# Edge network stage: segment sums of both record slots as plain fp32 matmuls, without the high/low split of the hidden rows

A Trainium2 kernel in raw Bass, reviewed for correctness before it was run.

## The reference

~~~python
import numpy as np
import jax
import jax.numpy as jnp
def _softmax(x, axis=-1):
    return jax.nn.softmax(x, axis=axis)
def _gelu(x):
    return jax.nn.gelu(x, approximate=True)
def _silu(x):
    return jax.nn.silu(x)
def _sigmoid(x):
    return jax.nn.sigmoid(x)
def _layernorm(x, axis=-1, eps=1e-05):
    m = jnp.mean(x, axis=axis, keepdims=True)
    v = jnp.var(x, axis=axis, keepdims=True)
    return (x - m) / jnp.sqrt(v + eps)
def _scatter_add(tgt, idx, src, axis=0):
    return tgt.at[idx].add(src)
def _segment_sum(src, seg, n):
    return jax.ops.segment_sum(src, seg, n)
kernel_name = 'mk_gnn_ffn_d2_gnn_r32_13c8d6'
def setup_inputs(seed: int=0):
    np.random.seed(seed)
    _w = jnp.asarray
    def _rec_inputs():
        import jax
        import jax.numpy as jnp
        _gk = jax.random.key(seed)
        x = -0.0006008 + 1.001 * jax.random.normal(jax.random.fold_in(_gk, 1), (3125, 256), jnp.float32)
        _s = jax.random.randint(jax.random.fold_in(_gk, 2), (25000,), 0, 3125, jnp.int32)
        _d = jax.random.randint(jax.random.fold_in(_gk, 3), (25000,), 0, 3125, jnp.int32)
        _loop = jnp.arange(3125, dtype=jnp.int32)
        src = jnp.concatenate([_s, _d, _loop])
        dst = jnp.concatenate([_d, _s, _loop])
        _o = jnp.argsort(dst, stable=True)
        src = src[_o]
        dst = dst[_o]
        edge_attr_16 = 0.000130101 + 1.00012 * jax.random.normal(jax.random.fold_in(_gk, 11), (53125, 16), jnp.float32)
        return (x, src, dst, edge_attr_16)
    x, src, dst, edge_attr_16 = _rec_inputs()
    def _L0_gnn_setup():
        import jax, jax.numpy as jnp
        import numpy as np
        N, NODE_DIM, EDGE_DIM, HIDDEN, E = (10000, 256, 16, 512, 10000)
        key = jax.random.key(seed)
        ks = jax.random.split(key, 12)
        def lin(kw, kb, fan_in, fan_out):
            bound = 1.0 / np.sqrt(fan_in)
            W = jax.random.uniform(kw, (fan_in, fan_out), jnp.float32, -bound, bound)
            b = jax.random.uniform(kb, (fan_out,), jnp.float32, -bound, bound)
            return (W, b)
        node_features = jax.random.normal(ks[0], (N, NODE_DIM), jnp.float32)
        edge_index = jax.random.randint(ks[1], (2, E), 0, N, jnp.int32)
        edge_features = jax.random.normal(ks[2], (E, EDGE_DIM), jnp.float32)
        mW1, mb1 = lin(ks[3], ks[4], 2 * NODE_DIM + EDGE_DIM, HIDDEN)
        mW2, mb2 = lin(ks[5], ks[6], HIDDEN, NODE_DIM)
        uW1, ub1 = lin(ks[7], ks[8], 2 * NODE_DIM, HIDDEN)
        uW2, ub2 = lin(ks[9], ks[10], HIDDEN, NODE_DIM)
        return {'node_features': node_features, 'edge_index': edge_index, 'edge_features': edge_features, 'mW1': mW1, 'mb1': mb1, 'mW2': mW2, 'mb2': mb2, 'uW1': uW1, 'ub1': ub1, 'uW2': uW2, 'ub2': ub2}
    _L0_gnn_all = _L0_gnn_setup()
    _L0_gnn_in = {k: v for k, v in _L0_gnn_all.items() if k in ('mW1', 'mb1', 'mW2', 'mb2', 'uW1', 'ub1', 'uW2', 'ub2')}
    del _L0_gnn_all
    def _L0_ffn_setup():
        import jax, jax.numpy as jnp
        import numpy as np
        B, A = (128, 8)
        IN, OUT = (256, 256)
        SH1, SH2 = (256, 128)
        EH1, EH2 = (128, 64)
        E, TOPK = (4, 2)
        def _shared_mlp(x, W1, b1, W2, b2, W3, b3):
            h = jax.nn.relu(x @ W1 + b1)
            h = jax.nn.relu(h @ W2 + b2)
            return h @ W3 + b3
        def _experts_mlp(x, eW1, eb1, eW2, eb2, eW3, eb3):
            h = jax.nn.relu(jnp.einsum('baf,efh->ebah', x, eW1) + eb1[:, None, None, :])
            h = jax.nn.relu(jnp.einsum('ebah,ehg->ebag', h, eW2) + eb2[:, None, None, :])
            o = jnp.einsum('ebag,ego->ebao', h, eW3) + eb3[:, None, None, :]
            return jnp.moveaxis(o, 0, -1)
        key = jax.random.key(seed)
        ks = jax.random.split(key, 16)
        s = 0.05
        return {'x': jax.random.normal(ks[0], (B, A, IN), jnp.float32), 'sW1': jax.random.normal(ks[1], (IN, SH1), jnp.float32) * s, 'sb1': jnp.zeros((SH1,), jnp.float32), 'sW2': jax.random.normal(ks[2], (SH1, SH2), jnp.float32) * s, 'sb2': jnp.zeros((SH2,), jnp.float32), 'sW3': jax.random.normal(ks[3], (SH2, OUT), jnp.float32) * s, 'sb3': jnp.zeros((OUT,), jnp.float32), 'eW1': jax.random.normal(ks[4], (E, IN, EH1), jnp.float32) * s, 'eb1': jnp.zeros((E, EH1), jnp.float32), 'eW2': jax.random.normal(ks[5], (E, EH1, EH2), jnp.float32) * s, 'eb2': jnp.zeros((E, EH2), jnp.float32), 'eW3': jax.random.normal(ks[6], (E, EH2, OUT), jnp.float32) * s, 'eb3': jnp.zeros((E, OUT), jnp.float32), 'gW': jax.random.normal(ks[7], (IN, E), jnp.float32) * s, 'gb': jnp.zeros((E,), jnp.float32)}
    _L0_ffn_all = _L0_ffn_setup()
    _L0_ffn_in = {k: v for k, v in _L0_ffn_all.items() if k in ('sW1', 'sb1', 'sW2', 'sb2', 'sW3', 'sb3', 'eW1', 'eb1', 'eW2', 'eb2', 'eW3', 'eb3', 'gW', 'gb')}
    del _L0_ffn_all
    def _L1_gnn_setup():
        import jax, jax.numpy as jnp
        import numpy as np
        N_NODES = 3125
        N_EDGES = 100000
        D_IN = 256
        D_HID = 256
        D_OUT = 256
        def _sage_conv(x, src, tgt, W_l, b_l, W_r):
            n = x.shape[0]
            msgs = x[src]
            agg = jax.ops.segment_sum(msgs, tgt, num_segments=n)
            deg = jax.ops.segment_sum(jnp.ones((src.shape[0],), x.dtype), tgt, num_segments=n)
            agg = agg / jnp.maximum(deg, 1.0)[:, None]
            return agg @ W_l + b_l + x @ W_r
        key = jax.random.key(seed)
        ks = jax.random.split(key, 8)
        x = jax.random.normal(ks[0], (N_NODES, D_IN), dtype=jnp.float32)
        edge_index = jax.random.randint(ks[1], (2, N_EDGES), 0, N_NODES, dtype=jnp.int64)
        s1 = 1.0 / np.sqrt(D_IN)
        s2 = 1.0 / np.sqrt(D_HID)
        return {'x': x, 'edge_index': edge_index, 'W_l1': jax.random.uniform(ks[2], (D_IN, D_HID), jnp.float32, -s1, s1), 'b1': jnp.zeros((D_HID,), jnp.float32), 'W_r1': jax.random.uniform(ks[3], (D_IN, D_HID), jnp.float32, -s1, s1), 'W_l2': jax.random.uniform(ks[4], (D_HID, D_OUT), jnp.float32, -s2, s2), 'b2': jnp.zeros((D_OUT,), jnp.float32), 'W_r2': jax.random.uniform(ks[5], (D_HID, D_OUT), jnp.float32, -s2, s2)}
    _L1_gnn_all = _L1_gnn_setup()
    _L1_gnn_in = {k: v for k, v in _L1_gnn_all.items() if k in ('W_l1', 'b1', 'W_r1', 'W_l2', 'b2', 'W_r2')}
    del _L1_gnn_all
    def _L1_ffn_setup():
        import jax, jax.numpy as jnp
        import numpy as np
        B, S, D = (8, 128, 256)
        H = 4 * D
        CAPACITY = 0.5
        key = jax.random.key(seed)
        ks = jax.random.split(key, 6)
        x = jax.random.normal(ks[0], (B, S, D), dtype=jnp.float32)
        attention_mask = jnp.zeros((B, 1, 1, S), dtype=jnp.float32)
        wr = jax.random.normal(ks[1], (D, 1), dtype=jnp.float32) * 0.02
        br = jnp.zeros((1,), dtype=jnp.float32)
        w1 = jax.random.normal(ks[2], (D, H), dtype=jnp.float32) * 0.02
        b1 = jnp.zeros((H,), dtype=jnp.float32)
        w2 = jax.random.normal(ks[3], (H, D), dtype=jnp.float32) * 0.02
        b2 = jnp.zeros((D,), dtype=jnp.float32)
        return {'x': x, 'attention_mask': attention_mask, 'wr': wr, 'br': br, 'w1': w1, 'b1': b1, 'w2': w2, 'b2': b2}
    _L1_ffn_all = _L1_ffn_setup()
    _L1_ffn_in = {k: v for k, v in _L1_ffn_all.items() if k in ('attention_mask', 'wr', 'br', 'w1', 'b1', 'w2', 'b2')}
    del _L1_ffn_all
    return {'x': x, 'src': src, 'dst': dst, 'edge_attr_16': edge_attr_16, 'L0_gnn_mW1': _L0_gnn_in['mW1'], 'L0_gnn_mb1': _L0_gnn_in['mb1'], 'L0_gnn_mW2': _L0_gnn_in['mW2'], 'L0_gnn_mb2': _L0_gnn_in['mb2'], 'L0_gnn_uW1': _L0_gnn_in['uW1'], 'L0_gnn_ub1': _L0_gnn_in['ub1'], 'L0_gnn_uW2': _L0_gnn_in['uW2'], 'L0_gnn_ub2': _L0_gnn_in['ub2'], 'L0_ffn_sW1': _L0_ffn_in['sW1'], 'L0_ffn_sb1': _L0_ffn_in['sb1'], 'L0_ffn_sW2': _L0_ffn_in['sW2'], 'L0_ffn_sb2': _L0_ffn_in['sb2'], 'L0_ffn_sW3': _L0_ffn_in['sW3'], 'L0_ffn_sb3': _L0_ffn_in['sb3'], 'L0_ffn_eW1': _L0_ffn_in['eW1'], 'L0_ffn_eb1': _L0_ffn_in['eb1'], 'L0_ffn_eW2': _L0_ffn_in['eW2'], 'L0_ffn_eb2': _L0_ffn_in['eb2'], 'L0_ffn_eW3': _L0_ffn_in['eW3'], 'L0_ffn_eb3': _L0_ffn_in['eb3'], 'L0_ffn_gW': _L0_ffn_in['gW'], 'L0_ffn_gb': _L0_ffn_in['gb'], 'L1_gnn_W_l1': _L1_gnn_in['W_l1'], 'L1_gnn_b1': _L1_gnn_in['b1'], 'L1_gnn_W_r1': _L1_gnn_in['W_r1'], 'L1_gnn_W_l2': _L1_gnn_in['W_l2'], 'L1_gnn_b2': _L1_gnn_in['b2'], 'L1_gnn_W_r2': _L1_gnn_in['W_r2'], 'L1_ffn_attention_mask': _L1_ffn_in['attention_mask'], 'L1_ffn_wr': _L1_ffn_in['wr'], 'L1_ffn_br': _L1_ffn_in['br'], 'L1_ffn_w1': _L1_ffn_in['w1'], 'L1_ffn_b1': _L1_ffn_in['b1'], 'L1_ffn_w2': _L1_ffn_in['w2'], 'L1_ffn_b2': _L1_ffn_in['b2']}
def reference(x, src, dst, edge_attr_16, L0_gnn_mW1, L0_gnn_mb1, L0_gnn_mW2, L0_gnn_mb2, L0_gnn_uW1, L0_gnn_ub1, L0_gnn_uW2, L0_gnn_ub2, L0_ffn_sW1, L0_ffn_sb1, L0_ffn_sW2, L0_ffn_sb2, L0_ffn_sW3, L0_ffn_sb3, L0_ffn_eW1, L0_ffn_eb1, L0_ffn_eW2, L0_ffn_eb2, L0_ffn_eW3, L0_ffn_eb3, L0_ffn_gW, L0_ffn_gb, L1_gnn_W_l1, L1_gnn_b1, L1_gnn_W_r1, L1_gnn_W_l2, L1_gnn_b2, L1_gnn_W_r2, L1_ffn_attention_mask, L1_ffn_wr, L1_ffn_br, L1_ffn_w1, L1_ffn_b1, L1_ffn_w2, L1_ffn_b2):
    import jax
    import jax.numpy as jnp
    def _L0_gnn_ref(node_features, edge_index, edge_features, mW1, mb1, mW2, mb2, uW1, ub1, uW2, ub2):
        import jax, jax.numpy as jnp
        import numpy as np
        N, NODE_DIM, EDGE_DIM, HIDDEN, E = (10000, 256, 16, 512, 10000)
        i_idx = edge_index[0]
        j_idx = edge_index[1]
        node_i = node_features[i_idx]
        node_j = node_features[j_idx]
        msg_input = jnp.concatenate([node_i, node_j, edge_features], axis=-1)
        h = jax.nn.relu(msg_input @ mW1 + mb1)
        messages = h @ mW2 + mb2
        aggregated = jax.ops.segment_sum(messages, i_idx, num_segments=node_features.shape[0])
        update_input = jnp.concatenate([node_features, aggregated], axis=-1)
        u = jax.nn.relu(update_input @ uW1 + ub1)
        updated = u @ uW2 + ub2
        return node_features + updated
    def _L0_ffn_ref(x, sW1, sb1, sW2, sb2, sW3, sb3, eW1, eb1, eW2, eb2, eW3, eb3, gW, gb):
        import jax, jax.numpy as jnp
        import numpy as np
        B, A = (128, 8)
        IN, OUT = (256, 256)
        SH1, SH2 = (256, 128)
        EH1, EH2 = (128, 64)
        E, TOPK = (4, 2)
        def _shared_mlp(x, W1, b1, W2, b2, W3, b3):
            h = jax.nn.relu(x @ W1 + b1)
            h = jax.nn.relu(h @ W2 + b2)
            return h @ W3 + b3
        def _experts_mlp(x, eW1, eb1, eW2, eb2, eW3, eb3):
            h = jax.nn.relu(jnp.einsum('baf,efh->ebah', x, eW1) + eb1[:, None, None, :])
            h = jax.nn.relu(jnp.einsum('ebah,ehg->ebag', h, eW2) + eb2[:, None, None, :])
            o = jnp.einsum('ebag,ego->ebao', h, eW3) + eb3[:, None, None, :]
            return jnp.moveaxis(o, 0, -1)
        all_out = _experts_mlp(x, eW1, eb1, eW2, eb2, eW3, eb3)
        shared = _shared_mlp(x, sW1, sb1, sW2, sb2, sW3, sb3)
        gates = jax.nn.softmax(x @ gW + gb, axis=-1)
        topv, topi = jax.lax.top_k(gates, TOPK)
        topw = jax.nn.softmax(topv, axis=-1)
        sel = jnp.take_along_axis(all_out, topi[:, :, None, :], axis=-1)
        gated = jnp.sum(sel * topw[:, :, None, :], axis=-1)
        return shared + gated
    def _L1_gnn_ref(x, edge_index, W_l1, b1, W_r1, W_l2, b2, W_r2):
        import jax, jax.numpy as jnp
        import numpy as np
        N_NODES = 3125
        N_EDGES = 100000
        D_IN = 256
        D_HID = 256
        D_OUT = 256
        def _sage_conv(x, src, tgt, W_l, b_l, W_r):
            n = x.shape[0]
            msgs = x[src]
            agg = jax.ops.segment_sum(msgs, tgt, num_segments=n)
            deg = jax.ops.segment_sum(jnp.ones((src.shape[0],), x.dtype), tgt, num_segments=n)
            agg = agg / jnp.maximum(deg, 1.0)[:, None]
            return agg @ W_l + b_l + x @ W_r
        src, tgt = (edge_index[0], edge_index[1])
        h = jax.nn.relu(_sage_conv(x, src, tgt, W_l1, b1, W_r1))
        logits = _sage_conv(h, src, tgt, W_l2, b2, W_r2)
        return logits
    def _L1_ffn_ref(x, attention_mask, wr, br, w1, b1, w2, b2):
        import jax, jax.numpy as jnp
        import numpy as np
        B, S, D = (8, 128, 256)
        H = 4 * D
        CAPACITY = 0.5
        b, s, d = x.shape
        weights = (jnp.einsum('bsd,do->bso', x, wr) + br)[..., 0]
        k = max(1, int(CAPACITY * s))
        kk = k - 1 if k > 1 else 1
        _, idx = jax.lax.top_k(weights, k)
        sel_idx = idx[:, :kk]
        sel = jnp.take_along_axis(x, sel_idx[:, :, None], axis=1)
        h = jax.nn.gelu(jnp.einsum('bkd,dh->bkh', sel, w1) + b1)
        y = jnp.einsum('bkh,hd->bkd', h, w2) + b2
        w_sel = jnp.take_along_axis(weights, sel_idx, axis=1)
        y = y * w_sel[..., None]
        batch_idx = jnp.arange(b)[:, None]
        processed = jnp.zeros_like(x).at[batch_idx, sel_idx].set(y)
        return processed + x
    edge_index = jnp.stack([src, dst])
    x = x + _L0_gnn_ref(_layernorm(x, axis=-1), edge_index, edge_attr_16, L0_gnn_mW1, L0_gnn_mb1, L0_gnn_mW2, L0_gnn_mb2, L0_gnn_uW1, L0_gnn_ub1, L0_gnn_uW2, L0_gnn_ub2)
    x = x + _L0_ffn_ref(_layernorm(x, axis=-1)[None], L0_ffn_sW1, L0_ffn_sb1, L0_ffn_sW2, L0_ffn_sb2, L0_ffn_sW3, L0_ffn_sb3, L0_ffn_eW1, L0_ffn_eb1, L0_ffn_eW2, L0_ffn_eb2, L0_ffn_eW3, L0_ffn_eb3, L0_ffn_gW, L0_ffn_gb)[0]
    x = x + _L1_gnn_ref(_layernorm(x, axis=-1), edge_index, L1_gnn_W_l1, L1_gnn_b1, L1_gnn_W_r1, L1_gnn_W_l2, L1_gnn_b2, L1_gnn_W_r2)
    x = x + _L1_ffn_ref(_layernorm(x, axis=-1)[None], L1_ffn_attention_mask, L1_ffn_wr, L1_ffn_br, L1_ffn_w1, L1_ffn_b1, L1_ffn_w2, L1_ffn_b2)[0]
    return x
_drawn_inputs = setup_inputs
def setup_inputs(seed=0):
    import zlib
    import numpy as np
    out = dict(_drawn_inputs(seed))
    spreads = {'L0_ffn_sb1': (0.0, 0.8),
     'L0_ffn_sb2': (0.0, 0.394),
     'L0_ffn_sb3': (0.0, 0.1),
     'L0_ffn_eb1': (0.0, 0.8),
     'L0_ffn_eb2': (0.0, 0.8),
     'L0_ffn_eb3': (0.0, 0.1),
     'L0_ffn_gb': (0.0, 0.701),
     'L1_gnn_b1': (0.0, 0.339),
     'L1_gnn_b2': (0.0, 0.1),
     'L1_ffn_b1': (0.0, 0.8),
     'L1_ffn_b2': (0.0, 0.8)}
    factors = {'edge_attr_16': 4.216,
     'L0_gnn_mb1': 5.108,
     'L0_gnn_ub1': 8.0,
     'L0_gnn_ub2': 4.384,
     'L0_ffn_eW1': 2.753,
     'L1_ffn_wr': 5.375,
     'L1_ffn_w1': 8.0,
     'L1_ffn_w2': 8.0}
    for name, (base, spread) in spreads.items():
        noise = np.random.default_rng([zlib.crc32(name.encode()), seed]).standard_normal(out[name].shape)
        drawn = base * np.exp(spread * noise) if base else spread * noise
        out[name] = jnp.asarray(drawn.astype(out[name].dtype))
    for name, factor in factors.items():
        out[name] = (out[name] * factor).astype(out[name].dtype)
    return out
~~~

## The kernel before

This version passed the check below.

Parts that the change does not touch are left out, as marked.

~~~python
from contextlib import ExitStack
import concourse.bass as bass
from concourse import mybir
ALU = mybir.AluOpType
ACT = mybir.ActivationFunctionType
AX = mybir.AxisListType
F32 = mybir.dt.float32
F32R = mybir.dt.float32r
F16 = mybir.dt.float16
BF16 = mybir.dt.bfloat16
I32 = mybir.dt.int32
U32 = mybir.dt.uint32
I16 = mybir.dt.int16
P = 128
N_NODES = 3125
D = 256
KD = D // P
HID = 512
KH = HID // P
N_EDGES = 53125
EDGE_DIM = 16
NT = -(-N_NODES // P)
NPAD = NT * P
EC = -(-N_EDGES // P)
EPAD = EC * P
GROUP = 2 * P
NG = (N_EDGES + NT * (GROUP - 1)) // GROUP
NSLOT = NG * GROUP
NCOL = 2 * NG
REC = 2 + 2 * EDGE_DIM
CH = 5
NCH = NT // CH
EPS = 1e-5
HB = 8
UNROLL = HB
TAB = EC // NT // UNROLL * UNROLL
BATCH = 8
class Names:
    pass
class Mem:
    def __init__(self, nc, ctx, prefix=""):
        self.nc, self.ctx, self.prefix, self.sems = nc, ctx, prefix, []
    def sb(self, name, shape, dt=F32):
        return self.ctx.enter_context(self.nc.sbuf_tensor(self.prefix + name, shape, dt))
    def ps(self, name, shape, dt=F32):
        return self.ctx.enter_context(self.nc.psum_tensor(self.prefix + name, shape, dt))
    def sem(self, name):
        self.sems.append(self.nc.alloc_semaphore(self.prefix + name))
        return self.sems[-1]
    def clear_sems(self):
        for sem in self.sems:
            self.nc.sync.sem_clear(sem)
            self.nc.release_semaphore(sem)
# ... lines 54 to 77 left out
def layer_norm_chunk(dve, done, at, x, xn, stats, small):
# ... lines 79 to 82 left out
    dve.tensor_tensor(mean, stats[:, :, 1], stats[:, :, 4], ALU.add).then_inc(done, 1)
    dve.tensor_tensor(diff, stats[:, :, 1], stats[:, :, 4], ALU.subtract).then_inc(done, 1)
    dve.tensor_tensor(var, stats[:, :, 2], stats[:, :, 5], ALU.add).then_inc(done, 1)
    dve.wait_ge(done, at + CH + 3)
# ... lines 87 to 110 left out
NEWTON = 4
LN_STEPS = 2 * CH + 9 + 4 * NEWTON
def stage_constants(nc, C):
    with ExitStack() as ctx:
        m = Mem(nc, ctx)
        s_iota, s_done = m.sem("s_iota"), m.sem("s_const")
        with nc.Block() as block:
            @block.gpsimd
            def _(pool):
                pool.iota(C.iota_i[:, :], [[1, P]], base=0, channel_multiplier=0).then_inc(s_iota, 1)
                pool.iota(C.iota_h[:, :], [[1, NCOL]], base=0, channel_multiplier=0,
                          allow_small_or_imprecise_dtypes=True).then_inc(s_iota, 1)
                pool.iota(C.part_i[:, :], [[0, 1]], base=0, channel_multiplier=1).then_inc(s_iota, 1)
            @block.vector
# ... lines 125 to 135 left out
def stage_prepare(nc, C, A, S):
    with ExitStack() as ctx:
# ... lines 138 to 201 left out
        with nc.Block() as block:
            @block.sync
            def _(sp):
# ... lines 205 to 209 left out
                for n in range(NSLOT // (29 * P)):
                    sp.dma_start(recs_v[n], fill[:, :, :].rearrange("p r w -> p (r w)")).then_inc(s_filled, 16)
                sp.wait_ge(s_low, 1)
                sp.wait_ge(s_order, 1)
                for h in range(2):
# ... lines 215 to 228 left out
            def _(pool):
# ... lines 230 to 236 left out
                pool.tensor_tensor(recs[:, :, 2 + EDGE_DIM:REC], attr[:, :].rearrange("p (c w) -> p c w", w=EDGE_DIM),
                                   recs[:, :, 2:2 + EDGE_DIM], ALU.subtract).then_inc(s_low, 1)
                pool.wait_ge(s_filled, 16 * (NSLOT // (29 * P)))
                with pool.Fori(0, EC // (2 * BATCH)) as i:
# ... lines 241 to 250 left out
            def _(act):
# ... lines 252 to 267 left out
                x_v = A.x.rearrange("(t p) d -> p t d", p=P)
                act.wait_ge(s_low, 1)
                for c in chunks(act):
                    wait_past(act, s_ln, LN_STEPS * c)
# ... lines 272 to 314 left out
            def _(dve):
# ... lines 316 to 319 left out
                for k in range(2):
# ... lines 321 to 345 left out
                    dve.sem_inc(s_cnt, 1)
                    dve.wait_ge(s_sum, k + 1)
                    step.link(dve.tensor_scalar(grp_i[:, :], acc[1][:, 0:NT], float(GROUP - 1), None, ALU.add))
                    step.link(dve.tensor_scalar(grp_i[:, :], grp_i[:, :], 8, None, ALU.logical_shift_right))
# ... lines 350 to 381 left out
                step.link(dve.tensor_tensor(col[:, :], col[:, :], pos[:, :], ALU.add))
                def hot(c, b):
                    dve.wait_ge(s_hot_used, c + 1)
                    dve.tensor_scalar(lane_one[b][:, :], C.iota_b[:, :], lane[:, bass.ds(c, 1)], None,
                                      ALU.is_equal).then_inc(s_lane, 1)
                    dve.tensor_scalar(col_hot[b][:, :], C.iota_h[:, :], col[:, bass.ds(c, 1)], None,
                                      ALU.is_equal).then_inc(s_col, 1)
                dve.wait_ge(s_low, 1)
                for c in chunks(dve):
                    dve.wait_ge(s_x, 16 * c + 16)
# ... lines 392 to 394 left out
                    for t in range(CH):
                        with dve.Fori(0, TAB // UNROLL) as g:
                            for b in range(UNROLL):
                                hot((CH * c + t) * TAB + UNROLL * g + b, b % HB)
                with dve.Fori(NT * TAB // UNROLL, EC // UNROLL) as g:
                    for b in range(UNROLL):
                        hot(UNROLL * g + b, b % HB)
                dve.wait_ge(s_table, 2)
                done = step
# ... lines 404 to 406 left out
            def _(pe):
                for k in range(2):
                    pe.wait_ge(s_cnt, k + 1)
                    pe.matmul(acc[0][:, 0:NT], C.before[:, :], cnt[:, :], start=True, stop=True)
                    pe.matmul(acc[1][:, 0:NT], C.ones[:, :], cnt[:, :], start=True, stop=True).then_inc(s_sum, 1)
                def place(c, b):
                    pe.wait_ge(s_col, c + 1)
                    pe.wait_ge(s_scaled, 2 * c + 2)
                    for k in range(2):
                        last = pe.matmul(acc[k][:, 0:NCOL], lane_hot[b][:, k, :], col_hot[b][:, :], start=False,
                                         stop=False)
                    last.then_inc(s_hot_used, 1)
                def edge_of_table(first):
                    for k in range(2):
                        last = pe.matmul(acc[k][:, 0:NCOL], C.zeros[:, :], C.zeros_w[:, :], start=first, stop=not first)
                    last.then_inc(s_table, 1)
                pe.wait_ge(s_bkt, 2)
                edge_of_table(True)
                pe.sem_inc(s_hot_used, HB)
                pe.wait_ge(s_w, 32)
                for c in chunks(pe):
                    for k in range(KD):
                        for h in range(2):
                            if k == 0 and h == 0:
                                pe.wait_ge(s_ln, LN_STEPS * c + LN_STEPS)
                            tiles = range(4) if h == 0 else range(4, CH)
                            wait_past(pe, s_xt, 4 * c + 2 * k + h - 1 if k else 4 * c)
                            for t in tiles:
                                last = pe.transpose(tr[h][:, (t % 4) * P:(t % 4 + 1) * P],
                                                    xnc[:, t, k * P:(k + 1) * P], C.ident[:, :])
                            last.then_inc(s_tr, 1)
                    for t in range(CH):
                        with pe.Fori(0, TAB // UNROLL) as g:
                            for b in range(UNROLL):
                                place((CH * c + t) * TAB + UNROLL * g + b, b % HB)
                        if t == 0:
                            pe.wait_ge(s_xt, 4 * c + 4)
                        for h, freed in enumerate((s_p, s_q)):
                            wait_past(pe, freed, CH * c + max(t - 1, 0))
                            for k in range(KD):
                                last = pe.matmul(pq[h][t % 2][:, :], xtc[:, k, t * P:(t + 1) * P], w_pq[:, h, k, :],
                                                 start=(k == 0), stop=(k == KD - 1))
                            last.then_inc(s_pq, 1)
                with pe.Fori(NT * TAB // UNROLL, EC // UNROLL) as g:
                    for b in range(UNROLL):
                        place(UNROLL * g + b, b % HB)
                edge_of_table(False)
def stage_edge_network(nc, C, A, S):
    with ExitStack() as ctx:
        m = Mem(nc, ctx)
        GB, TB = 4, 8
        G, T = 2 * GB, 2 * TB
        NI = NG // G
        assert NI * G == NG
        p_hl = m.sb("p_hl", [P, NT, 2, HID], F32R)
        with ExitStack() as early:
            w_c = Mem(nc, early).sb("w_c", [P, HID])
            w_ch = Mem(nc, early).sb("w_ch", [P, HID])
        h_hi, h_lo = ([m.sb(f"h_{n}{b}", [P, HID], F32R) for b in range(2)] for n in ("hi", "lo"))
        w_cat = m.sb("w_cat", [P, HID], F32R)
        rb = [m.sb(f"rb{b}", [P, GB, 2 * REC]) for b in range(2)]
        wide = [m.sb(f"wide{b}", [P, 2, P]) for b in range(2)]
        hot = [m.sb(f"hot{b}", [P, 2, P], F32R) for b in range(4)]
        trs = [m.sb(f"trs{b}", [P, 4, P], F32R) for b in range(2)]
        qg = [m.sb(f"qg{b}", [P, HID]) for b in range(TB)]
        hb = [m.sb(f"hb{b}", [P, HID]) for b in range(4)]
        p_tr = [m.ps(f"p_tr{b}", [P, 4, P]) for b in range(2)]
        p_h = [m.ps(f"p_h{b}", [P, HID]) for b in range(4)]
        p_sum = [m.ps(f"p_sum{b}", [P, HID]) for b in range(2)]
        deg_g = m.sb("deg_g", [P, G])
        s_p, s_p_high, s_p_low = [m.sem(f"e_p{c}") for c in range(NCH)], m.sem("e_p_high"), m.sem("e_p_low")
        s_w, s_rec = m.sem("e_w"), [m.sem(f"e_rec{b}") for b in range(2)]
        s_gath = [m.sem(f"e_gath{b}") for b in range(TB)]
        s_init, s_agg_zero, s_prep = m.sem("e_init"), m.sem("e_agg_zero"), m.sem("e_prep")
        s_wide, s_hot, s_tr, s_trs = m.sem("e_wide"), m.sem("e_hot"), m.sem("e_tr"), m.sem("e_trs")
        s_h, s_add, s_relu, s_low, s_sum, s_acc = (
            m.sem(n) for n in ("e_h", "e_add", "e_relu", "e_low", "e_sum", "e_acc"))
        recs_v = S.recs[0:NSLOT, :].rearrange("(g p j) w -> p g (j w)", p=P, j=2)
        def ahead(i, q, n):
            return (i, q + n) if q + n < G else (i + 1, q + n - G)
        def behind(i, q, n):
            return (i, q - n) if q >= n else (i - 1, q - n + G)
        def edges(i, step):
            step(0, True, False)
            with i.Fori(1, NI - 1) as it:
                step(it, False, False)
            step(NI - 1, False, True)
        with nc.Block() as block:
            @block.sync
            def _(sp):
                c0 = 2 * D
                for n in range(2):
                    sp.dma_start(rb[n][:, :, :], recs_v[:, GB * n:GB * n + GB, :]).then_inc(s_rec[n], 16)
                sp.wait_ge(s_init, 1)
                for r in range(4):
                    sp.dma_start(w_c[16 * r:16 * r + 16, :], A.mW1[c0:c0 + EDGE_DIM, :]).then_inc(s_w, 16)
                for r in range(2):
                    sp.dma_start(w_c[64 + r:65 + r, :], A.mb1.rearrange("(a n) -> a n", a=1)).then_inc(s_w, 16)
                for c in range(NCH):
                    sp.dma_start(p_hl[:, c * CH:(c + 1) * CH, 1, :].bitcast(F32), chunk(S.p, c)).then_inc(s_p[c], 16)
                with sp.Fori(1, NI) as i:
                    for b in range(2):
                        sp.wait_ge(s_add, T * i + TB * b - TB)
                        sp.dma_start(rb[b][:, :, :], recs_v[:, bass.ds(G * i + GB * b, GB), :]).then_inc(s_rec[b], 16)
            @block.gpsimd
            def _(pool):
# ... lines 513 to 517 left out
                def gathers(i, first, last):
                    for b in range(2):
                        pool.wait_ge(s_rec[b], 16 * i + 16)
                        pool.nop(nofuse=True)
                        for r in range(TB):
                            if not (first and b == 0):
                                pool.wait_ge(s_add, T * i + TB * b - TB + r + 1)
                                pool.nop(nofuse=True)
                            at = (r % 2) * REC + 1
                            pool.indirect_dma_start(
# ... lines 528 to 532 left out
            def _(act):
# ... lines 534 to 540 left out
                                   ACT.Copy).then_inc(s_p_high, 1)
                act.wait_ge(s_init, 6)
                def widen(i, q):
                    b = q // GB
                    act.wait_ge(s_rec[b], 16 * i + 16)
                    src = rb[b][:, q % GB, :].rearrange("p (j w) -> p j w", w=REC)[:, :, 2:REC]
                    both = wide[q % 2][:, :, 0:64].rearrange("p j (h w) -> p j h w", h=2)
                    act.activation(both, src.rearrange("p j (a w) -> p j a w", a=1).to_broadcast([P, 2, 2, 32]),
                                   ACT.Copy).then_inc(s_wide, 1)
                def take(i, q):
                    act.wait_ge(s_tr, G * i + q + 1)
                    act.activation(trs[q % 2][:, 0:2, :], p_tr[q % 2][:, 0:2, :], ACT.Copy).then_inc(s_trs, 1)
                    act.activation(trs[q % 2][:, 2:4, :], p_tr[q % 2][:, 2:4, :], ACT.Copy,
                                   accum_out=deg_g[:, q:q + 1]).then_inc(s_trs, 1)
                def body(i, first, last):
                    if first:
                        widen(i, 0)
                        widen(i, 1)
                        take(i, 0)
                    for q in range(G):
                        if not (last and q >= G - 2):
                            widen(*ahead(i, q, 2))
                        if not (last and q == G - 1):
                            take(*ahead(i, q, 1))
                        for j in range(2):
                            t = 2 * q + j
                            act.wait_ge(s_add, T * i + t + 1)
                            dst = hb[t % 4] if j == 0 else h_hi[q % 2]
                            act.activation(dst[:, :], hb[t % 4][:, :], ACT.Relu).then_inc(s_relu, 1)
                edges(act, body)
            @block.vector
            def _(dve):
                dve.memset(C.agg[:, :, :], 0.0).then_inc(s_agg_zero, 1)
                dve.wait_ge(s_prep, 2)
                dve.tensor_tensor(w_cat[32:64, :], w_c[32:64, :], w_ch[32:64, :], ALU.subtract).then_inc(s_prep, 1)
                dve.tensor_tensor(w_cat[64:96, :], w_c[64:96, :], w_ch[64:96, :], ALU.subtract).then_inc(s_prep, 1)
                dve.wait_ge(s_prep, 4)
                dve.tensor_copy(w_cat[64:65, :], w_ch[64:65, :]).then_inc(s_prep, 1)
                for c in range(NCH):
                    high, low = (p_hl[:, c * CH:(c + 1) * CH, n, :] for n in range(2))
                    dve.wait_ge(s_p_high, c + 1)
                    dve.tensor_tensor(low, low.bitcast(F32), high.bitcast(F32), ALU.subtract).then_inc(s_p_low, 1)
                iota = C.iota_f[:, :].rearrange("p (a n) -> p a n", a=1)
                def one_hot(i, q):
                    b = q // GB
                    dve.wait_ge(s_rec[b], 16 * i + 16)
                    node = rb[b][:, q % GB, :].rearrange("p (j w) -> p j w", w=REC)[:, :, 0:1]
                    dve.tensor_tensor(hot[q % 4][:, :, :], iota.to_broadcast([P, 2, P]), node.to_broadcast([P, 2, P]),
                                      ALU.is_equal).then_inc(s_hot, 1)
                def accumulate(i, q, bucket):
                    dve.wait_ge(s_sum, G * i + q + 1)
                    wait_past(dve, s_acc, 2 * (G * i + q))
                    agg = C.agg[:, bass.ds(bucket, 1), :].rearrange("p a n -> p (a n)")
                    dve.tensor_tensor(agg, p_sum[q % 2][:, :], agg, ALU.add).then_inc(s_acc, 1)
                    deg = C.deg_src[:, bass.ds(bucket, 1)]
                    dve.tensor_tensor(deg, deg_g[:, q:q + 1], deg, ALU.add).then_inc(s_acc, 1)
                def low_part(i, q):
                    dve.wait_ge(s_relu, T * i + 2 * q + 2)
                    dve.scalar_tensor_tensor(out=h_lo[q % 2][:, :], in0=hb[(2 * q + 1) % 4][:, :], scalar=0.0,
                                             in1=h_hi[q % 2][:, :].bitcast(F32), op0=ALU.max,
                                             op1=ALU.subtract).then_inc(s_low, 1)
                def body(i, first, last):
                    if first:
                        dve.wait_ge(s_init, 6)
                        dve.wait_ge(s_agg_zero, 1)
                        one_hot(i, 0)
                        one_hot(i, 1)
                    for q in range(G):
                        if q > 0 and not (first and q < 2):
                            accumulate(*behind(i, q, 2), buckets.pop(0))
                        if not (last and q >= G - 2):
                            if not (first and q < 2):
                                dve.wait_ge(s_sum, G * i + q - 1)
                            one_hot(*ahead(i, q, 2))
                        if not (first and q == 0):
                            low_part(*behind(i, q, 1))
                        for j in range(2):
                            t = 2 * q + j
                            dve.wait_ge(s_h, T * i + t + 1)
                            dve.wait_ge(s_gath[t % TB], 16 * (2 * i + t // TB) + 16)
                            dve.tensor_tensor(hb[t % 4][:, :], p_h[t % 4][:, :], qg[t % TB][:, :],
                                              ALU.add).then_inc(s_add, 1)
                        if q == 0:
                            since = 0 if first else G * i - 2
                            count = G - 2 if first else G + 2 if last else G
                            buckets = list(load_buckets(nc, dve, C.bucket[0:1, 0, bass.ds(since, count)]))
                            if not first:
                                accumulate(i - 1, G - 2, buckets.pop(0))
                    if last:
                        low_part(i, G - 1)
                        for q in (G - 2, G - 1):
                            accumulate(i, q, buckets.pop(0))
                edges(dve, body)
            @block.tensor
            def _(pe):
                def transposes(i, q):
                    pe.wait_ge(s_wide, G * i + q + 1)
                    pe.wait_ge(s_hot, G * i + q + 1)
                    for j in range(2):
                        pe.transpose(p_tr[q % 2][:, j, :], wide[q % 2][:, j, :], C.ident[:, :])
                    for j in range(2):
                        last = pe.transpose(p_tr[q % 2][:, 2 + j, :], hot[q % 4][:, j, :].bitcast(F32), C.ident[:, :])
                    last.then_inc(s_tr, 1)
                def hidden(i, q, bucket, first):
                    pe.wait_ge(s_trs, 2 * (G * i + q) + 2)
                    for j in range(2):
                        t = 2 * q + j
                        if not (first and t < 4):
                            pe.wait_ge(s_add, T * i + t - 3)
                        for h in range(2):
                            pe.matmul(p_h[t % 4][:, :], trs[q % 2][:, 2 + j, :],
                                      p_hl[:, bass.ds(bucket, 1), h, :].rearrange("p a n -> p (a n)"),
                                      start=(h == 0), stop=False)
                        pe.matmul(p_h[t % 4][:, :], trs[q % 2][:, j, :], w_cat[:, :], start=False,
                                  stop=True).then_inc(s_h, 1)
                def sums(i, q, first):
                    if not (first and q < 2):
                        pe.wait_ge(s_acc, 2 * (G * i + q) - 2)
                    for j in range(2):
                        t = 2 * q + j
                        pe.wait_ge(s_relu, T * i + t + 1)
                        if j == 0:
                            pe.matmul(p_sum[q % 2][:, :], hot[q % 4][:, j, :].bitcast(F32), hb[t % 4][:, :],
                                      start=True, stop=False)
                        else:
                            pe.matmul(p_sum[q % 2][:, :], hot[q % 4][:, j, :], h_hi[q % 2][:, :],
                                      start=False, stop=False)
                            pe.wait_ge(s_low, G * i + q + 1)
                            pe.matmul(p_sum[q % 2][:, :], hot[q % 4][:, j, :], h_lo[q % 2][:, :],
                                      start=False, stop=True).then_inc(s_sum, 1)
                def body(i, first, last):
                    if first:
                        pe.wait_ge(s_p_low, NCH)
                        pe.wait_ge(s_prep, 5)
                        transposes(i, 0)
                    for q in range(G):
                        if not (last and q == G - 1):
                            transposes(*ahead(i, q, 1))
                        if q == 0:
                            buckets = load_buckets(nc, pe, C.bucket[0:1, 0, bass.ds(G * i, G)])
                        hidden(i, q, buckets[q], first)
                        if q > 0:
                            sums(i, q - 1, first)
                        elif not first:
                            sums(i - 1, G - 1, False)
                    if last:
                        sums(i, G - 1, False)
                edges(pe, body)
def load_buckets(nc, eng, ap):
    return nc.values_load_multi_w_load_instructions(ap, engines=[eng.engine], min_val=0, max_val=NT - 1)[1]
class Banks:
    def __init__(self, m, name, n, per):
        self.banks = [m.ps(f"{name}{b}", [P, HID]) for b in range(n)]
        self.full, self.empty, self.per = m.sem(f"{name}_full"), m.sem(f"{name}_empty"), per
    def to_fill(self, pe, c, g):
        n = len(self.banks)
        wait_past(pe, self.empty, self.per * c + (g - n + 1 if g >= n else 0))
        return self.banks[g % n]
    def to_take(self, eng, c, g):
        eng.wait_ge(self.full, self.per * c + g + 1)
        return self.banks[g % len(self.banks)]
HALVES = ((0, 3), (3, CH))
def transpose_chunk(pe, c, src, tr, ident, full, empty, blocks=KD):
    for k in range(blocks):
        for h, (a, b) in enumerate(HALVES):
            wait_past(pe, empty, 2 * blocks * c + (2 * k + h - 1 if k else 0))
            for t in range(a, b):
                last = pe.transpose(tr[h][:, (t - a) * P:(t - a + 1) * P], src[:, t, k * P:(k + 1) * P], ident)
            last.then_inc(full, 1)
def take_transposed(act, c, dst, tr, full, empty, blocks=KD):
# ... lines 711 to 722 left out
def stage_update(nc, C, A, S):
    with ExitStack() as ctx:
# ... lines 725 to 727 left out
        deg = m.sb("deg", [P, NPAD])
        u1 = m.sb("u1", [P, KH, HID])
        u1b = m.sb("u1b", [P, KH])
        u2 = m.sb("u2", [P, KH, D])
# ... lines 732 to 738 left out
        NA, NV = 2 * KD + 2 * KH, CH
        aggT = m.sb("aggT", [P, KH, CH * P])
        agg = m.sb("agg_c", [P, CH, HID])
        s_agg = m.sem("u_agg")
        tr = [m.ps(f"u_tr{b}", [P, HID]) for b in range(2)]
        hidden, out = Banks(m, "u_h", 4, NA), Banks(m, "u_o", 2, NV)
        s_trf, s_tre = m.sem("u_trf"), m.sem("u_tre")
# ... lines 746 to 748 left out
        with nc.Block() as block:
            @block.sync
            def _(sp):
                sp.dma_start(S.deg.rearrange("(t p) -> p t", p=P), C.deg_src[:, :],
                             allow_slow_non_contiguous=True).then_inc(s_deg, 16)
                def biases():
                    sp.wait_ge(s_zero, 2)
# ... lines 756 to 786 left out
            def _(act):
                act.dma_start(w2[:, :, :], rows_on_partitions(A.mW2)).then_inc(s_w, 16)
                act.dma_start(u1[:, :, :], rows_on_partitions(A.uW1)).then_inc(s_w, 16)
                act.dma_start(u2[:, :, :], rows_on_partitions(A.uW2)).then_inc(s_w, 16)
                act.dma_start(u1b[:, :], by_feature(A.ub1), allow_slow_non_contiguous=True).then_inc(s_w, 16)
                act.dma_start(u2b[:, 0, :], on_all(A.ub2)).then_inc(s_w, 16)
                for c in chunks(act):
# ... lines 794 to 818 left out
            def _(pe):
                for c in chunks(pe):
# ... lines 821 to 825 left out
                    for k in range(KD):
                        for h, (a, b) in enumerate(HALVES):
# ... lines 828 to 831 left out
                            pe.matmul(dst, b2[:, k * P:(k + 1) * P], deg[:, bass.ds((c * CH + a) * P, (b - a) * P)],
                                      start=False, stop=True).then_inc(hidden.full, 1)
                    pe.wait_ge(s_xT, 16 * c + 16)
                    for k in range(KH):
# ... lines 836 to 852 left out
def stage_experts(nc, C, A, S):
    NE, EH1, EH2 = A.eW1.shape[0], A.eW1.shape[2], A.eW2.shape[2]
    SH1, SH2 = A.sW1.shape[1], A.sW2.shape[1]
    KS = SH1 // P
    assert EH1 == P and SH2 == P and EH2 < P
    with ExitStack() as ctx:
# ... lines 859 to 873 left out
        NA, NV = 2 * (KS + 1 + 2 * NE), 1 + 3 * CH
# ... lines 875 to 879 left out
        A_GROUPS = [("s1", k) for k in range(KS)] + [("e1", e) for e in range(NE)] + [("s2", 0)] + \
                   [("e2", e) for e in range(NE)]
        GSTEPS, MIX = 23, 5 * CH
        with nc.Block() as block:
# ... lines 884 to 921 left out
            def _(act):
                for dst, src in ((w_s1[:, :, :], rows_on_partitions(A.sW1)), (w_g[:, :, :], rows_on_partitions(A.gW)),
                                 (b_g[:, 0, :], on_all(A.gb)), (b_s1[:, :], by_feature(A.sb1)),
                                 (b_e1[:, :], A.eb1.rearrange("e p -> p e")), (b_s2[:, :], by_feature(A.sb2)),
                                 (b_e2[:, :], A.eb2.rearrange("e p -> p e")), (b_s3[:, 0, :], on_all(A.sb3))):
                    act.dma_start(dst, src, allow_slow_non_contiguous=True).then_inc(s_w, 16)
                for c in chunks(act):
                    take_transposed(act, c, xT, tr, s_trf, s_tre)
# ... lines 930 to 947 left out
            def _(dve):
# ... lines 949 to 952 left out
                def gates(c):
# ... lines 954 to 968 left out
                    step(dve.tensor_reduce(c1[:, :, 0], lg[:, :, :], AX.X, ALU.max))
                    dve.tensor_tensor(lg[:, :, :], lg[:, :, :], c1[:, :, :].to_broadcast(wide), ALU.subtract).then_inc(s_lg, 1)
                    dve.wait_ge(s_ex, 2 * c + 1)
                    step(dve.tensor_reduce(c1[:, :, 0], ex[:, :, :], AX.X, ALU.add))
# ... lines 973 to 977 left out
                    pick(gt, c2, second)
                    dve.tensor_tensor(c3[:, :, :], c2[:, :, :], c1[:, :, :], ALU.subtract).then_inc(s_lg, 1)
                    dve.wait_ge(s_ex, 2 * c + 2)
                    step(dve.tensor_scalar(c1[:, :, :], c4[:, :, :], 1.0, None, ALU.add))
# ... lines 982 to 1054 left out
def stage_project(nc, C, A, S, layer):
    W_l = A.W_l1 if layer == 0 else A.W_l2
    with ExitStack() as ctx:
# ... lines 1058 to 1066 left out
        HSTEPS = 3 + CH
        X = 16 if layer == 0 else 1
        with nc.Block() as block:
# ... lines 1070 to 1087 left out
            def _(act):
                for c in chunks(act):
                    if layer == 1:
                        act.wait_ge(s_h, HSTEPS * c + HSTEPS)
                        wait_past(act, s_trf, 4 * c)
                        act.activation(x[:, :, :], h[:, :, :], ACT.Relu).then_inc(s_x, 1)
                    wait_past(act, out.full, CH * c)
                    wait_past(act, s_xT_st, 16 * c)
                    take_transposed(act, c, xT, tr, s_trf, s_tre)
            @block.vector
            def _(dve):
                def second_rows(c):
                    at = HSTEPS * c
                    dve.tensor_scalar(rdeg[:, :, :], C.nbr[:, bass.ds(c * CH, CH), D:D + 1], 1.0, None,
                                      ALU.max).then_inc(s_h, 1)
                    dve.wait_ge(s_h, at + 1)
                    dve.reciprocal(rdeg[:, :, :], rdeg[:, :, :]).then_inc(s_h, 1)
                    dve.wait_ge(s_h, at + 2)
                    wait_past(dve, s_x, c)
                    for t in range(CH):
                        tile = bass.ds(c * CH + t, 1)
                        dve.scalar_tensor_tensor(out=h[:, t, :], in0=C.nbr[:, tile, 0:D].rearrange("p a n -> p (a n)"),
                                                 scalar=rdeg[:, t, :], in1=C.z[:, tile, :].rearrange("p a n -> p (a n)"),
                                                 op0=ALU.mult, op1=ALU.add).then_inc(s_h, 1)
                    dve.wait_ge(s_h, at + 2 + CH)
                    dve.tensor_tensor(h[:, :, :], h[:, :, :], b_r[:, :, :].to_broadcast([P, CH, D]), ALU.add).then_inc(s_h, 1)
                def products(c):
                    wait_past(dve, s_y_st, 16 * c)
# ... lines 1116 to 1144 left out
def stage_neighbours(nc, C, A, S, layer):
    W_r = A.W_r1 if layer == 0 else A.W_r2
    with ExitStack() as ctx:
        m = Mem(nc, ctx, f"nbr{layer}_")
        HB_T, HB_G = 8, 4
        T, G = 2 * HB_T, 2 * HB_G
        NI = NG // G
        SUMS = 4
        assert NT + 1 < NI - 1
        W = D + 2
# ... lines 1155 to 1171 left out
        with nc.Block() as block:
# ... lines 1173 to 1181 left out
            def _(pool):
                for b in range(T):
                    pool.memset(yg[b][:, D:W], 1.0).then_inc(s_zero, 1)
                def gathers(i, first, last, tile):
                    for b in range(2):
                        pool.wait_ge(s_idx, 2 * i + b + 1)
                        pool.nop(nofuse=True)
                        for r in range(HB_T):
                            t = HB_T * b + r
                            if not first and r % 2 == 0:
                                pool.wait_ge(s_sum, G * i + t // 2 - G + 1)
                                pool.nop(nofuse=True)
                            pool.indirect_dma_start(yg[t][:, 0:D], None, S.y[:, :],
# ... lines 1195 to 1213 left out
            def _(dve):
# ... lines 1215 to 1220 left out
                def accumulate(i, q, bucket):
                    dve.wait_ge(s_sum, G * i + q + 1)
                    wait_past(dve, s_acc, G * i + q)
                    nbr = C.nbr[:, bass.ds(bucket, 1), :].rearrange("p a n -> p (a n)")
                    dve.tensor_tensor(nbr, p_sum[q % SUMS][:, 0:W], nbr, ALU.add).then_inc(s_acc, 1)
                def body(i, first, last, tile):
                    if first:
# ... lines 1228 to 1240 left out
            def _(pe):
                pe.wait_ge(s_w, 16)
                pe.wait_ge(s_zero, T)
                def body(i, first, last, tile):
# ... lines 1245 to 1250 left out
                    for q in range(G):
                        if not (first and q < SUMS):
                            pe.wait_ge(s_acc, G * i + q - SUMS + 1)
                        if q % HB_G == 0:
                            pe.wait_ge(s_hot, 2 * i + q // HB_G + 1)
                        for j in range(2):
                            t = 2 * q + j
                            pe.wait_ge(s_gath[t], 16 * i + 16)
                            last_mm = pe.matmul(p_sum[q % SUMS][:, 0:W], hot[t // HB_T][:, t % HB_T, :], yg[t][:, :],
                                                start=(j == 0), stop=(j == 1))
                        last_mm.then_inc(s_sum, 1)
                bodies(pe, body)
def stage_last(nc, C, A, S, out_ap):
    NHID = A.w1.shape[1]
    KF = NHID // P
    KEEP = max(1, N_NODES // 2) - 1
    with ExitStack() as ctx:
# ... lines 1268 to 1284 left out
        NA = 2 * KF
# ... lines 1286 to 1292 left out
        with nc.Block() as block:
            @block.sync
            def _(sp):
# ... lines 1296 to 1298 left out
                sp.dma_start(w1[:, :, :], rows_on_partitions(A.w1)).then_inc(s_w, 16)
                sp.dma_start(b1[:, :], by_feature(A.b1f), allow_slow_non_contiguous=True).then_inc(s_w, 16)
                sp.dma_start(w2[:, :, :], rows_on_partitions(A.w2)).then_inc(s_w, 16)
                sp.dma_start(b2[:, 0, :], on_all(A.b2f)).then_inc(s_w, 16)
# ... lines 1303 to 1312 left out
                sp.dma_start(S.route.rearrange("(t p) -> p t", p=P), route[:, :],
                             allow_slow_non_contiguous=True).then_inc(s_row, 16)
                sp.wait_ge(s_row, 16)
                sp.dma_start(row[:, :], on_all(S.route[0:N_NODES])).then_inc(s_row_in, 16)
# ... lines 1317 to 1321 left out
            def _(pool):
# ... lines 1323 to 1330 left out
                def residual(c):
                    pool.wait_ge(s_ln, LN_STEPS * c + LN_STEPS)
                    pool.tensor_tensor(C.z[:, bass.ds(c * CH, CH), :], x3[:, :, :], y[:, :, :], ALU.add).then_inc(s_sum, 1)
                load_ahead(pool, addends, residual)
                pool.wait_ge(s_w, 64)
# ... lines 1336 to 1364 left out
            def _(dve):
# ... lines 1366 to 1369 left out
                for c in chunks(dve):
                    wait_past(dve, s_xn_st, 16 * c)
                    wait_past(dve, s_sum, c)
                    dve.wait_ge(s_r, 2 * c + 2)
                    for t in range(CH):
# ... lines 1375 to 1437 left out
def build(nc, A, out):
    with ExitStack() as ctx:
        m = Mem(nc, ctx)
        C, S = Names(), Names()
# ... lines 1442 to 1455 left out
        def dram(name, shape, dt=F32):
            return nc.dram_tensor(name, shape, dt).ap()
# ... lines 1458 to 1481 left out
_INS = {"mW1": "L0_gnn_mW1", "mb1": "L0_gnn_mb1", "mW2": "L0_gnn_mW2", "mb2": "L0_gnn_mb2", "uW1": "L0_gnn_uW1",
# ... lines 1483 to 1488 left out
def kernel(**inputs):
# ... lines 1490 to 1504 left out
    for short, a in host.items():
        arrays[f"in_{short}"] = a
        setattr(A, short, nc.dram_tensor(f"in_{short}", a.shape, _mybir.dt.from_np(a.dtype), kind="ExternalInput").ap())
    out = nc.dram_tensor("out_0", (NPAD, D), F32, kind="ExternalOutput").ap()
# ... lines 1509 to 1512 left out
~~~

## The change

The change simplifies the aggregation of the hidden rows in `stage_edge_network`. Both slots of a pair now go through ReLU in place in `hb` and are summed with an fp32 one-hot matmul, where the second slot used to be split into two float32r parts. The tiles `h_hi` and `h_lo`, the Vector step `low_part` and the semaphore `s_low` go away. This takes work off VectorE and leaves two matmuls per pair.

~~~diff
--- before.py
+++ after.py
@@ -461,13 +461,12 @@
         p_hl = m.sb("p_hl", [P, NT, 2, HID], F32R)
         with ExitStack() as early:
             w_c = Mem(nc, early).sb("w_c", [P, HID])
             w_ch = Mem(nc, early).sb("w_ch", [P, HID])
-        h_hi, h_lo = ([m.sb(f"h_{n}{b}", [P, HID], F32R) for b in range(2)] for n in ("hi", "lo"))
         w_cat = m.sb("w_cat", [P, HID], F32R)
         rb = [m.sb(f"rb{b}", [P, GB, 2 * REC]) for b in range(2)]
         wide = [m.sb(f"wide{b}", [P, 2, P]) for b in range(2)]
-        hot = [m.sb(f"hot{b}", [P, 2, P], F32R) for b in range(4)]
+        hot = [m.sb(f"hot{b}", [P, 2, P]) for b in range(4)]
         trs = [m.sb(f"trs{b}", [P, 4, P], F32R) for b in range(2)]
         qg = [m.sb(f"qg{b}", [P, HID]) for b in range(TB)]
         hb = [m.sb(f"hb{b}", [P, HID]) for b in range(4)]
         p_tr = [m.ps(f"p_tr{b}", [P, 4, P]) for b in range(2)]
@@ -478,10 +477,10 @@
         s_w, s_rec = m.sem("e_w"), [m.sem(f"e_rec{b}") for b in range(2)]
         s_gath = [m.sem(f"e_gath{b}") for b in range(TB)]
         s_init, s_agg_zero, s_prep = m.sem("e_init"), m.sem("e_agg_zero"), m.sem("e_prep")
         s_wide, s_hot, s_tr, s_trs = m.sem("e_wide"), m.sem("e_hot"), m.sem("e_tr"), m.sem("e_trs")
-        s_h, s_add, s_relu, s_low, s_sum, s_acc = (
-            m.sem(n) for n in ("e_h", "e_add", "e_relu", "e_low", "e_sum", "e_acc"))
+        s_h, s_add, s_relu, s_sum, s_acc = (
+            m.sem(n) for n in ("e_h", "e_add", "e_relu", "e_sum", "e_acc"))
         recs_v = S.recs[0:NSLOT, :].rearrange("(g p j) w -> p g (j w)", p=P, j=2)
         def ahead(i, q, n):
             return (i, q + n) if q + n < G else (i + 1, q + n - G)
         def behind(i, q, n):
@@ -564,10 +563,9 @@
                             take(*ahead(i, q, 1))
                         for j in range(2):
                             t = 2 * q + j
                             act.wait_ge(s_add, T * i + t + 1)
-                            dst = hb[t % 4] if j == 0 else h_hi[q % 2]
-                            act.activation(dst[:, :], hb[t % 4][:, :], ACT.Relu).then_inc(s_relu, 1)
+                            act.activation(hb[t % 4][:, :], hb[t % 4][:, :], ACT.Relu).then_inc(s_relu, 1)
                 edges(act, body)
             @block.vector
             def _(dve):
                 dve.memset(C.agg[:, :, :], 0.0).then_inc(s_agg_zero, 1)
@@ -593,13 +591,8 @@
                     agg = C.agg[:, bass.ds(bucket, 1), :].rearrange("p a n -> p (a n)")
                     dve.tensor_tensor(agg, p_sum[q % 2][:, :], agg, ALU.add).then_inc(s_acc, 1)
                     deg = C.deg_src[:, bass.ds(bucket, 1)]
                     dve.tensor_tensor(deg, deg_g[:, q:q + 1], deg, ALU.add).then_inc(s_acc, 1)
-                def low_part(i, q):
-                    dve.wait_ge(s_relu, T * i + 2 * q + 2)
-                    dve.scalar_tensor_tensor(out=h_lo[q % 2][:, :], in0=hb[(2 * q + 1) % 4][:, :], scalar=0.0,
-                                             in1=h_hi[q % 2][:, :].bitcast(F32), op0=ALU.max,
-                                             op1=ALU.subtract).then_inc(s_low, 1)
                 def body(i, first, last):
                     if first:
                         dve.wait_ge(s_init, 6)
                         dve.wait_ge(s_agg_zero, 1)
@@ -611,10 +604,8 @@
                         if not (last and q >= G - 2):
                             if not (first and q < 2):
                                 dve.wait_ge(s_sum, G * i + q - 1)
                             one_hot(*ahead(i, q, 2))
-                        if not (first and q == 0):
-                            low_part(*behind(i, q, 1))
                         for j in range(2):
                             t = 2 * q + j
                             dve.wait_ge(s_h, T * i + t + 1)
                             dve.wait_ge(s_gath[t % TB], 16 * (2 * i + t // TB) + 16)
@@ -626,9 +617,8 @@
                             buckets = list(load_buckets(nc, dve, C.bucket[0:1, 0, bass.ds(since, count)]))
                             if not first:
                                 accumulate(i - 1, G - 2, buckets.pop(0))
                     if last:
-                        low_part(i, G - 1)
                         for q in (G - 2, G - 1):
                             accumulate(i, q, buckets.pop(0))
                 edges(dve, body)
             @block.tensor
@@ -638,9 +628,9 @@
                     pe.wait_ge(s_hot, G * i + q + 1)
                     for j in range(2):
                         pe.transpose(p_tr[q % 2][:, j, :], wide[q % 2][:, j, :], C.ident[:, :])
                     for j in range(2):
-                        last = pe.transpose(p_tr[q % 2][:, 2 + j, :], hot[q % 4][:, j, :].bitcast(F32), C.ident[:, :])
+                        last = pe.transpose(p_tr[q % 2][:, 2 + j, :], hot[q % 4][:, j, :], C.ident[:, :])
                     last.then_inc(s_tr, 1)
                 def hidden(i, q, bucket, first):
                     pe.wait_ge(s_trs, 2 * (G * i + q) + 2)
                     for j in range(2):
@@ -658,17 +648,11 @@
                         pe.wait_ge(s_acc, 2 * (G * i + q) - 2)
                     for j in range(2):
                         t = 2 * q + j
                         pe.wait_ge(s_relu, T * i + t + 1)
-                        if j == 0:
-                            pe.matmul(p_sum[q % 2][:, :], hot[q % 4][:, j, :].bitcast(F32), hb[t % 4][:, :],
-                                      start=True, stop=False)
-                        else:
-                            pe.matmul(p_sum[q % 2][:, :], hot[q % 4][:, j, :], h_hi[q % 2][:, :],
-                                      start=False, stop=False)
-                            pe.wait_ge(s_low, G * i + q + 1)
-                            pe.matmul(p_sum[q % 2][:, :], hot[q % 4][:, j, :], h_lo[q % 2][:, :],
-                                      start=False, stop=True).then_inc(s_sum, 1)
+                        last = pe.matmul(p_sum[q % 2][:, :], hot[q % 4][:, j, :], hb[t % 4][:, :],
+                                         start=(j == 0), stop=(j == 1))
+                    last.then_inc(s_sum, 1)
                 def body(i, first, last):
                     if first:
                         pe.wait_ge(s_p_low, NCH)
                         pe.wait_ge(s_prep, 5)
~~~

## The check

The check is the build for the chip, then a run in the instruction-level simulator with its race detector on. The run must end, and the outputs must be finite and agree with the reference within bounds. The ways it can end:

A. it passes
B. a data race: two accesses to the same memory (SBUF, PSUM or DRAM) that nothing orders, a PSUM bank conflict among them
C. a semaphore race: a wait that different increments can meet, or an increment or clear that is not ordered with a wait and can change what the wait sees
D. deadlock or hang: instructions wait on each other for ever, whether the build finds the cycle, the simulator stops, or the run times out
E. NaN or inf turns up in an output or on the way
F. wrong values: finite, but they differ from the reference by more than the check allows
G. a read of memory that was never written or still holds another tile's data, or an access out of bounds
H. the build refuses the kernel: no space, an operand or instruction that the hardware rules do not allow, or a check of the builder such as low-precision accumulation
I. the chip stops the program with an error

## The review, before the run

**`hb` ring, four buffers.** DVE writes `hb[t % 4]`, ACT rewrites it in place after `act.wait_ge(s_add, T * i + t + 1)`, and PE reads it after `pe.wait_ge(s_relu, T * i + t + 1)`. Before step q overwrites the buffers of step q-2, DVE needs `s_sum` at G*i+q-1.
- `dve.wait_ge(s_sum, G * i + q - 1)` gives exactly that. At q = 0 it asks for G*i-1, the sum of (i-1, G-2).
- In the last trip, at q >= G-2, `accumulate(*behind(i, q, 2), ...)` waits for the same value.
- In the first trip, q < 2 is first use.

The lost DVE wait on `s_relu` is therefore covered through `s_sum`.

**`hot` and `p_sum`.** `hot[(q+2) % 4]` is rewritten after the same `s_sum` wait. `p_sum[q % 2]` restarts after `s_acc >= 2*(G*i+q)-2`, which is both increments of q-2. The start and stop flags are right for two matmuls. Safe.

**Counts.** `s_sum` still rises once per q and `s_relu` twice per q. `s_low` has neither waits nor increments left. Only waits were removed, so no new cycle appears. NG = 232 and NI = 29, so the trips are unchanged.

**dtypes.** `hot` is F32 for the transposes and for both matmuls. The old j = 0 path already paired a bitcast F32 `hot` with F32 `hb`. `trs`, `p_hl` and `w_cat` stay F32R together. Numerics of the sum do not get worse.

**SBUF placement.** `w_c` and `w_ch` are entered on the stack `early`, which closes before the next allocation. Their bytes are free again, although the instructions emitted later still use both tensors.
- Before the change, the next allocations were `h_hi0` and `h_hi1`, 512 fp32 or 2048 bytes per partition each. They covered `w_c` and `w_ch` exactly. They were first written by the ReLU of an odd slot, long after the weights were prepared.
- That line is now gone, and the next tensors slide down. With `w_c` at X and `w_ch` at X+2048, `w_cat` takes X to X+2048, exactly `w_c`.
- `rb0` is 4 * 68 * 4 = 1088 bytes and takes X+2048 to X+3136. `rb1` takes X+3136 to X+4224. Together they cover all of `w_ch`.

Both overlays are live at the same time.
- SP issues `sp.dma_start(rb[n][:, :, :], ...)` as its first work, with no wait.
- `w_ch` is filled in the preparation, in lines not shown. DVE reads it after `dve.wait_ge(s_prep, 2)` in `w_c[32:64, :], w_ch[32:64, :], ALU.subtract`.
- None of the preparation waits shown here involves `s_rec`. The first visible ACT wait on it is in `widen`. The record DMA and the write of `w_ch` hit the same bytes.
- The Trainium skill's DMA page ("DMA: Bandwidth & Descriptors") says that DMAs of one issuing engine do not complete in FIFO order.
- The Pool gathers start on `s_rec[0]` alone and take indices from `rb`. The write of `w_ch` races with those reads, and can replace node indices by weight bits.

The `w_cat`/`w_c` overlay also harms values. The first subtraction writes `w_cat[32:64, :]` over its own input. If the high part has already been copied into `w_cat`, the low part comes out as zero.

**Least trust:** the `with ExitStack() as early:` block followed directly by `w_cat` and `rb`. The detector should report the `rb`/`w_ch` conflict in the first microseconds, before any output exists. Passing would require an allocator that does not reuse the released bytes, and the `early` block has no other purpose than that reuse.

Chances: A 8%, B 79%, C 1%, D 1%, E 2%, F 4%, G 4%, H 1%, I 0%.

Forecast: B

## The result

The version read memory that it had not written, or went out of bounds.

~~~text
RuntimeError: Attempt to read data for sbuf tensor rb0 (id: 94) accessed memory that's potentially conflicting with
  - w_ch (line 44, 
~~~

## The repair

A later version passed the same check. Against the failing version:

~~~diff
--- before.py
+++ after.py
@@ -453,21 +453,19 @@
                 edge_of_table(False)
 def stage_edge_network(nc, C, A, S):
     with ExitStack() as ctx:
         m = Mem(nc, ctx)
         GB, TB = 4, 8
         G, T = 2 * GB, 2 * TB
         NI = NG // G
         assert NI * G == NG
         p_hl = m.sb("p_hl", [P, NT, 2, HID], F32R)
-        with ExitStack() as early:
-            w_c = Mem(nc, early).sb("w_c", [P, HID])
-            w_ch = Mem(nc, early).sb("w_ch", [P, HID])
+        w_c, w_ch = m.sb("w_c", [P, HID]), m.sb("w_ch", [P, HID])
         w_cat = m.sb("w_cat", [P, HID], F32R)
         rb = [m.sb(f"rb{b}", [P, GB, 2 * REC]) for b in range(2)]
         wide = [m.sb(f"wide{b}", [P, 2, P]) for b in range(2)]
         hot = [m.sb(f"hot{b}", [P, 2, P]) for b in range(4)]
         trs = [m.sb(f"trs{b}", [P, 4, P], F32R) for b in range(2)]
         qg = [m.sb(f"qg{b}", [P, HID]) for b in range(TB)]
         hb = [m.sb(f"hb{b}", [P, HID]) for b in range(4)]
         p_tr = [m.ps(f"p_tr{b}", [P, 4, P]) for b in range(2)]
         p_h = [m.ps(f"p_h{b}", [P, HID]) for b in range(4)]
~~~

## Why

**The cause.** The diff deletes the allocation of `h_hi` and `h_lo`. That line stood directly behind this block:

`with ExitStack() as early:`

The block allocates `w_c` and `w_ch` and closes at once. Their bytes go back to the allocator, but instructions emitted later still use both tensors. Whichever tensors are allocated next share those bytes.

**Before the change.** Each `[P, HID]` fp32 tensor takes 512 * 4 = 2048 bytes per partition. With `w_c` at X and `w_ch` at X+2048, the next two tensors, `h_hi0` and `h_hi1`, covered them exactly.

That sharing was ordered:
- The last visible read of `w_ch` is the copy into `w_cat[64:65, :]`, which brings `s_prep` to 5.
- PE waits `pe.wait_ge(s_prep, 5)` before its first transposes.
- `s_h`, then `s_add`, then the ReLU into `h_hi` all follow from that.

So `h_hi` was first written after `w_c` and `w_ch` were dead.

**After the change.** The next allocations are `w_cat` and then `rb`.
- `w_cat` takes X to X+2048, over `w_c`.
- One `rb` buffer is GB * 2 * REC * 4 = 4 * 68 * 4 = 1088 bytes. `rb0` takes X+2048 to X+3136 and `rb1` takes X+3136 to X+4224.
- `w_ch` ends at X+4096, so both record buffers lie on it.

The tool confirms the pair `rb0` and `w_ch`. The exact offsets are worked out from the allocation order and are not printed by the run.

**The order of events.**
- SP fills `rb0` and `rb1` as its first work, with no wait.
- It then waits for `s_init` and loads `w_c`. The code that writes `w_ch` is left out, but DVE subtracts `w_ch` from `w_c` only after `dve.wait_ge(s_prep, 2)`.
- On DVE, `one_hot(0, 0)`, which reads `rb0`, comes in code order after all the `w_ch` work.
- ACT in `widen` and Pool in `gathers` read the records once `s_rec` is reached. Nothing visible there looks at who wrote those bytes last.

The simulator can refuse a read of bytes that another tensor wrote last. The message fits that: it says that a read of `rb0` accessed memory potentially conflicting with `w_ch`. It names `rb0` as the tensor being read, so the mirror case, a `w_ch` read on bytes claimed by `rb0`, is not what was reported.

**The repair.** One line does it:

`w_c, w_ch = m.sb("w_c", [P, HID]), m.sb("w_ch", [P, HID])`

Both tensors now live for the whole stage, so nothing overlays them. This cures the fault, because the shared bytes are gone along with any need to order them. It costs 4096 bytes per partition, and the change had freed 8192 by dropping four `h_*` tensors.

The repair touches nothing else. The fp32 matmuls, the in-place ReLU and the removal of `s_low` stand unchanged in the passing version and have no part in the fault.

**Not settled.** The message as printed breaks off in its list after `w_ch`. It does not say which instruction read `rb0`, nor which write put the bytes in the hands of `w_ch`. The `w_cat` over `w_c` overlay follows from the same arithmetic, but no run reported it.

## On a chip

Yes, by the code, though not run on a chip: a write of `w_ch` that lands after the record DMA replaces node indices and edge features in `rb` with other data. The Trainium skill's page "Trainium Architecture — The Big Picture" calls unsynchronised concurrent access to the same memory a real hazard, and no line shown makes the chip object by itself; what a gather does with a replaced index depends on arguments that are left out.

## The review in hindsight

The review named the cause: the closed `early` stack, the slide of the allocations, and `rb` over `w_ch`, with the right byte counts. What decided it was asking what `h_hi` had been covering before it went.

It chose the wrong letter. The step was "The detector should report the `rb`/`w_ch` conflict in the first microseconds", with G at 4%. That took for granted that the race detector would speak before the check on whose bytes are being read.

The visible code gave grounds for G as well. SP issues the record DMA first, ahead of `sp.wait_ge(s_init, 1)` and the `w_c` loads. DVE reaches `one_hot(0, 0)` only after its `w_ch` work. Pool's first gathers start on `s_rec[0]` alone, so a read of `rb0` through bytes that `w_ch` had since taken was possible. The code alone does not say which check would speak first. The review did see that a `w_ch` write could replace indices which the Pool gathers read from `rb`, but it counted that as a race and did not set it against the simulator's refusal of such a read.

## What to carry to other kernels

When a change deletes or moves an allocation, list what follows every tensor whose scope closes before its last use. The deleted tensor may have been the harmless tenant of those bytes. For each new pair on one address, compare the first write of the new tensor with the last access of the old one, and look for the wait that orders them. If the two lifetimes overlap or nothing orders them, follow one byte from write to read: the simulator can refuse a read through bytes that another tensor has claimed as such, and need not report it as a race.
